# A change to a kernel

A Trainium2 kernel in raw Bass for eight cores. Each change is traced through the code before it is run; then its result is given, and at the end why.

## The inputs

From the reference program:

~~~python
kernel_name = 'mk_sandwich_d1_jaxref_2048_acc702'
def setup_inputs(seed: int = 0):
    np.random.seed(seed)
    _w = jnp.asarray
    def _L0_attn_setup():
        import jax, jax.numpy as jnp
        import numpy as np
        B, L, C, K = (4, 1024, 32, 64)
        key = jax.random.key(seed)
        k1, k2, k3, k4, k5 = jax.random.split(key, 5)
        scale = 1.0 / np.sqrt(K)
        return {'x': jax.random.normal(k1, (B, L, C * K), dtype=jnp.float32), 'Wqkv': jax.random.normal(k2, (C, K, 3 * K), dtype=jnp.float32) * scale, 'bqkv': jax.random.normal(k3, (C, 3 * K), dtype=jnp.float32) * 0.02, 'Wout': jax.random.normal(k4, (K, K), dtype=jnp.float32) * scale, 'bout': jax.random.normal(k5, (K,), dtype=jnp.float32) * 0.02}
    _L0_attn_in = _L0_attn_setup()
    def _L0_ffn_setup():
        import jax, jax.numpy as jnp
        import numpy as np
        DIM_IN = 2048
        DIM_HIDDEN = 8192
        key = jax.random.key(seed)
        k_x, k_g, k_u, k_d = jax.random.split(key, 4)
        s_in = 1.0 / np.sqrt(DIM_IN)
        s_hid = 1.0 / np.sqrt(DIM_HIDDEN)
        x = jax.random.normal(k_x, (4, 2048, DIM_IN), dtype=jnp.float32)
        w_gate = jax.random.uniform(k_g, (DIM_HIDDEN, DIM_IN), jnp.float32, -s_in, s_in)
        w_up = jax.random.uniform(k_u, (DIM_HIDDEN, DIM_IN), jnp.float32, -s_in, s_in)
        w_down = jax.random.uniform(k_d, (DIM_IN, DIM_HIDDEN), jnp.float32, -s_hid, s_hid)
        return {'x': x, 'w_gate': w_gate, 'w_up': w_up, 'w_down': w_down}
    _L0_ffn_in = _L0_ffn_setup()
    _d = {
        "L0_attn_x": _L0_attn_in["x"],
        "L0_attn_Wqkv": _L0_attn_in["Wqkv"],
        "L0_attn_bqkv": _L0_attn_in["bqkv"],
        "L0_attn_Wout": _L0_attn_in["Wout"],
        "L0_attn_bout": _L0_attn_in["bout"],
        "L0_ffn_w_gate": _L0_ffn_in["w_gate"],
        "L0_ffn_w_up": _L0_ffn_in["w_up"],
        "L0_ffn_w_down": _L0_ffn_in["w_down"],
    }
    _x0 = _d["L0_attn_x"]
    _d["L0_attn_x"] = jax.random.normal(jax.random.fold_in(jax.random.key(seed), 1), (4, 4096, 2048), dtype=_x0.dtype)
    del _x0
    return _d
~~~

## The kernel

This version passes the check below. Parts that the changes do not touch are left out, as marked.

~~~python
import numpy as np
import concourse.bass as bass
import concourse.mybir as mybir
from concourse.bass_utils import run_bass_kernel_spmd
F32 = mybir.dt.float32
BF16 = mybir.dt.bfloat16
AF = mybir.ActivationFunctionType
ALU = mybir.AluOpType
NCORES = 8
D = 2048
HID = 8192
TOK = 2048
T = 128
NC = TOK // T
W = 512
NW = TOK // W
# ... lines 17 to 23 stand in the diff
NR = 4
NCAST = 8
def atoms(g):
    s = g - FFN0
    if s < 0 or s >= 64 * NW:
        return []
    w, r = divmod(s, 64)
    return [(w, a) for a in range(3 * r // 2, 3 * (r + 1) // 2)]
def piece(a):
    if a < 32:
        return "gu", 0, a
    if a < 48:
        return "down", 0, a - 32
    if a < 80:
        return "gu", 1, a - 16
    return "down", 1, a - 80
def build_program():
    nc = bass.Bass("TRN2", target_bir_lowering=False)
    xH = nc.dram_tensor("xH", [TOK, D], F32, kind="ExternalInput").ap()
# ... lines 43 to 52 left out
    x2h = nc.dram_tensor("x2h", [TOK, D], BF16, kind="Internal").ap()
    xnh = nc.dram_tensor("xnh", [TOK, D], BF16, kind="Internal").ap()
    yT = nc.dram_tensor("yT", [D, TOK], F32, kind="ExternalOutput").ap()
    yv = yT.rearrange("(fp p) tok -> p fp tok", p=128)
    A_ = nc.alloc_sbuf_tensor
# ... lines 58 to 68 left out
    xb_sb = [A_(f"xb_sb{i}", [128, NFT * T], BF16) for i in range(NX)]
    sq_sb = A_("sq_sb", [128, NFT * T], BF16)
    xn1_sb = A_("xn1_sb", [128, NFT * T], BF16)
    es_sb = A_("es_sb", [128, NE * 4096], BF16)
    q_sb = [A_(f"q_sb{i}", [128, 16 * T], BF16) for i in range(2)]
    k_sb = [A_(f"k_sb{i}", [128, 32 * T], BF16) for i in range(2)]
    v_sb = [A_(f"v_sb{i}", [128, 16 * T], BF16) for i in range(2)]
# ... lines 76 to 79 left out
    ao_sb = A_("ao_sb", [128, NFT * T], BF16)
    a_sb = {n: A_(f"a_sb{n}", [128, T], BF16) for n in (1, 2, 3)}
    b_sb = {n: A_(f"b_sb{n}", [128, T], BF16) for n in (1, 2, 3)}
    mean_sb = A_("mean_sb", [128, T], F32)
    msq_sb = A_("msq_sb", [128, T], F32)
    var_sb = A_("var_sb", [128, T], F32)
    xn2_sb = A_("xn2_sb", [128, 4 * NFT * T], BF16)
    gated_sb = A_("gated_sb", [128, 32 * W], BF16)
    y2_sb = A_("y2_sb", [128, NFT * W], BF16)
    e1_sb = A_("e1_sb", [128, W], F32)
    m_sb = [A_(f"m_sb{i}", [128, W], BF16) for i in range(2)]
    sqw_sb = [A_(f"sqw_sb{i}", [128, W], BF16) for i in range(2)]
    x2s_sb = [A_(f"x2s_sb{i}", [128, W], BF16) for i in range(2)]
    outs_sb = A_("outs_sb", [128, W], F32)
    a4_sb = A_("a4_sb", [128, W], BF16)
    b4_sb = A_("b4_sb", [128, W], BF16)
    mean4_sb = A_("mean4_sb", [128, W], F32)
    P_ = nc.alloc_psum_tensor
    fps = [P_(f"fps{i}", [128, 512], F32) for i in range(4)]
    acc = [P_(f"acc{i}", [128, 512], F32) for i in range(2)]
    mps = [P_(f"mps{i}", [128, 512], F32) for i in range(2)]
    xn2v = xn2_sb.ap().rearrange("p (c f t) -> p c f t", c=4, f=NFT)
    aov = ao_sb.ap().rearrange("p (f t) -> p f t", f=NFT)
    def es(n):
        return es_sb.ap()[:, (n % NE) * 4096:(n % NE + 1) * 4096]
    S_ = nc.alloc_semaphore
    d_wq, d_wout, d_bias = S_("d_wq"), S_("d_wout"), S_("d_bias")
    d_x = [S_(f"d_x{i}") for i in range(NX)]
# ... lines 108 to 115 stand in the diff
    d_end = [S_(f"d_end{i}") for i in range(8)]
    p_st = {n: S_(f"p_st{n}") for n in (1, 2, 3)}
    p_qkv, p_acc, p_tile, p_st4 = S_("p_qkv"), S_("p_acc"), S_("p_tile"), S_("p_st4")
    a_sq = {n: S_(f"a_sq{n}") for n in (1, 2, 3)}
    a_rs = {n: S_(f"a_rs{n}") for n in (1, 2, 3)}
    a_qkv, a_ao, a_exp, a_rz = S_("a_qkv"), S_("a_ao"), S_("a_exp"), S_("a_rz")
    a_sig, a_y2, a_sq4, a_rs4 = S_("a_sig"), S_("a_y2"), S_("a_sq4"), S_("a_rs4")
    v_init = S_("v_init")
# ... lines 124 to 132 stand in the diff
        o = 2 * 4096 + 1024 * (dt % 8)
# ... lines 134 to 143 stand in the diff
                tensor.matmul(out=mps[bank].ap()[:, 0:T], lhsT=ones_sb.ap(),
                              rhs=src.ap()[:, ft * T:(ft + 1) * T],
                              start=(ft == 0), stop=(ft == NFT - 1), skip_group_check=True)
            tensor.wait_ge(a_sq[k], c + 1)
            for ft in range(NFT):
                mm = tensor.matmul(out=mps[bank].ap()[:, T:2 * T], lhsT=ones_sb.ap(),
                                   rhs=sq_sb.ap()[:, ft * T:(ft + 1) * T],
                                   start=(ft == 0), stop=(ft == NFT - 1), skip_group_check=True)
            mm.then_inc(p_st[k], 1)
        def in_stats(c):
            tensor.wait_ge(d_x[c % NX], x_count(c))
            if c == 0:
                tensor.wait_ge(v_init, 1)
            else:
                tensor.wait_ge(a_qkv, 8 * c)
            stats(1, c, xb_sb[c % NX], 0)
        def out_stats(c):
            tensor.wait_ge(a_ao, 4 * c + 4)
# ... lines 162 to 187 stand in the diff
                        cp, r0, r1, blk = 4 * u + i, 64 * b, 64 * b + 64, 16
                    else:
                        cp, r0, r1 = 8 * (u % 2) + 4 * b + i, 0, 128
                        blk = 0 if u < 6 else 32
                    mm = tensor.matmul(
                        out=mps[b].ap()[:, i * T:(i + 1) * T],
                        lhsT=wq_sb.ap()[r0:r1, (blk + cp) * 128:(blk + cp + 1) * 128],
                        rhs=xn1_sb.ap()[r0:r1, cp * T:(cp + 1) * T],
                        start=True, stop=True)
            mm.then_inc(p_qkv, 1)
        def accumulate(n):
            half, jj = n // 8, n % 8
            tensor.wait_ge(v_p, n + 1)
            if jj == 0:
                if n == 0:
                    tensor.wait_ge(d_wout, 16)
                else:
                    tensor.wait_ge(a_ao, 2 * half)
# ... lines 206 to 211 left out
                            lhsT=wout_sb.ap()[:, 64 * par:64 * par + 64],
                            rhs=pv[:, j, par, 8 * mh:8 * mh + 8, :],
                            start=(jj == 0 and j == 0), stop=(jj == 7 and j == 1),
                            tile_position=(0, 64 * par), skip_group_check=True)
            mm.then_inc(p_acc, 1)
        def stats4(w, dt):
            tensor.wait_ge(v_y2, 16 * w + dt + 1)
            tensor.matmul(out=fps[2].ap(), lhsT=ones_sb.ap(),
                          rhs=y2_sb.ap()[:, dt * W:(dt + 1) * W],
                          start=(dt == 0), stop=(dt == NFT - 1))
            tensor.wait_ge(a_sq4, 16 * w + dt + 1)
            tensor.matmul(out=fps[3].ap(), lhsT=ones_sb.ap(), rhs=sqw_sb[dt % 2].ap(),
                          start=(dt == 0), stop=(dt == NFT - 1)).then_inc(p_st4, 1)
        def gate_up(w, a, h):
            n = 64 * w + h
            fb = 2 * (h % 2)
            for i in range(2):
                t = 192 * w + 2 * a + i
# ... lines 230 to 237 stand in the diff
                    tensor.wait_ge(v_gated, n - 1)
                if h == 32:
                    tensor.wait_ge(a_y2, 16 * w + 15 + i)
                elif h == 0 and w > 0:
                    tensor.wait_ge(v_y2, 16 * (w - 1) + 15 + i)
                elif h == 1 and w > 0:
                    tensor.wait_ge(v_ln4, 4 * (w - 1) + 3)
                for ft in range(NFT):
                    mm = tensor.matmul(out=fps[fb + i].ap(),
                                       lhsT=ring_sb[t % NR].ap()[:, ft * 128:(ft + 1) * 128],
                                       rhs=xn2v[:, :, ft, :],
                                       start=(ft == 0), stop=(ft == NFT - 1))
                mm.then_inc(p_tile, 1)
        def down(w, a, hh, dt):
            for i in range(2):
                t = 192 * w + 2 * a + i
                tensor.wait_ge(d_ring[t % NR], 16 * (t // NR + 1))
                if i == 0:
                    if dt == 0:
                        tensor.wait_ge(v_gated, 64 * w + 32 * hh + 31)
                    elif dt >= 2 and hh == 0:
                        tensor.wait_ge(a_y2, 16 * w + dt - 1)
                    elif dt >= 2:
                        tensor.wait_ge(v_y2, 16 * w + dt - 1)
                for sh in range(16):
# ... lines 263 to 265 left out
                    mm = tensor.matmul(out=fps[dt % 2].ap(),
                                       lhsT=ring_sb[t % NR].ap()[:, sh * 128:(sh + 1) * 128],
                                       rhs=gated_sb.ap()[:, ht * W:(ht + 1) * W],
                                       start=(ht == 0), stop=(ht == 31))
                mm.then_inc(p_tile, 1)
# ... lines 271 to 273 left out
            kind, hh, i = piece(a)
            if kind == "gu":
                gate_up(w, a, i)
                if i == 0 and w > 0:
                    stats4(w - 1, 14)
                    stats4(w - 1, 15)
            else:
                down(w, a, hh, i)
        in_stats(0)
        for u in range(8):
            qkv(0, u)
        for g in range(NSTEP):
            c, k = divmod(g, 16)
            if 2 <= g < NOP + 2:
                accumulate(g - 2)
            at = atoms(g)
            if at:
                ffn(*at[0])
# ... lines 292 to 305 stand in the diff
        stats4(NW - 1, 14)
        stats4(NW - 1, 15)
    def dve_program(vector):
        vector.memset(ones_sb.ap(), 1.0).then_inc(v_init, 1)
        vector.memset(cst_sb.ap()[:, 0:1], EPS)
        vector.memset(cst_sb.ap()[:, 1:2], 1.0).then_inc(v_init, 1)
        def norm_math(k, c):
            sem, n0, bank = v_ln[k], 4 * c, 1 if k == 3 else 0
            vector.wait_ge(p_st[k], c + 1)
            vector.tensor_scalar_mul(out=mean_sb.ap(), in0=mps[bank].ap()[:, 0:T],
                                     scalar1=1.0 / D).then_inc(sem, 1)
            vector.wait_ge(sem, n0 + 1)
            vector.tensor_mul(out=msq_sb.ap(), in0=mean_sb.ap(), in1=mean_sb.ap()).then_inc(sem, 1)
            vector.wait_ge(sem, n0 + 2)
            vector.scalar_tensor_tensor(out=var_sb.ap(), in0=mps[bank].ap()[:, T:2 * T],
                                        scalar=1.0 / D, in1=msq_sb.ap(), op0=ALU.mult,
# ... lines 322 to 335 stand in the diff
            q = q_sb[c % 2].ap().rearrange("p (j t) -> p j t", j=16)[:, 2 * jj:2 * jj + 2, ts]
            k = k_sb[c % 2].ap().rearrange("p (e t) -> p e t", e=32)[:, :, ts]
            s = es(n).rearrange("p (j e t) -> p j e t", j=2, e=32)
            if n % 16 == 0:
                vector.wait_ge(a_qkv, 8 * c + 6)
            if n >= NE:
                vector.wait_ge(p_acc, n - NE + 1)
            vector.tensor_tensor(out=s, in0=q.unsqueeze(2).broadcast_to([128, 2, 32, 64]),
                                 in1=k.unsqueeze(1).broadcast_to([128, 2, 32, 64]),
                                 op=ALU.mult).then_inc(v_s, 1)
        def row_sums(n):
            e = es(n).rearrange("p (j x) -> p j x", j=2)
            z = zs_sb.ap().rearrange("p (j x) -> p j x", j=2)
            vector.wait_ge(a_exp, n + 1)
            vector.tensor_add(out=z, in0=e[:, :, 0:1024], in1=e[:, :, 1024:2048]).then_inc(v_z, 1)
            for i, ww in enumerate((512, 256, 128)):
                vector.wait_ge(v_z, 5 * n + 1 + i)
                vector.tensor_add(out=z[:, :, 0:ww], in0=z[:, :, 0:ww],
# ... lines 354 to 359 left out
        def weigh(n):
# ... lines 361 to 366 left out
            if n % 16 == 0:
                vector.wait_ge(a_qkv, 8 * c + 8)
# ... lines 369 to 374 left out
            vector.tensor_tensor(out=p, in0=p,
                                 in1=u.unsqueeze(2).broadcast_to([128, 2, 32, 64]),
                                 op=ALU.mult).then_inc(v_p, 1)
        def gated(w, h):
# ... lines 379 to 383 left out
            vector.wait_ge(p_tile, 192 * w + 2 * (h + 16 * (h // 32)) + 2)
            vector.wait_ge(v_t1, n + 1)
            if h == 32:
                vector.wait_ge(p_tile, 192 * w + 96)
            elif h == 0 and w > 0:
                vector.wait_ge(p_tile, 192 * w)
            vector.tensor_mul(out=gated_sb.ap()[:, hs * W:(hs + 1) * W],
                              in0=m_sb[pb].ap(), in1=fps[fb + 1].ap()).then_inc(v_gated, 1)
        def add_half(w, dt):
            y = y2_sb.ap()[:, dt * W:(dt + 1) * W]
            vector.wait_ge(p_tile, 192 * w + 160 + 2 * dt + 2)
            if dt == 0:
                vector.wait_ge(a_y2, 16 * w + 16)
            vector.tensor_add(out=y, in0=y, in1=fps[dt % 2].ap()).then_inc(v_y2, 1)
        def out_math(w):
            n0 = 4 * w
            vector.wait_ge(p_st4, 16 * w + 16)
            vector.tensor_scalar_mul(out=mean4_sb.ap(), in0=fps[2].ap(),
                                     scalar1=1.0 / D).then_inc(v_ln4, 1)
            vector.wait_ge(v_ln4, n0 + 1)
            vector.tensor_mul(out=e1_sb.ap(), in0=mean4_sb.ap(),
                              in1=mean4_sb.ap()).then_inc(v_ln4, 1)
            vector.wait_ge(v_ln4, n0 + 2)
            vector.scalar_tensor_tensor(out=e1_sb.ap(), in0=fps[3].ap(), scalar=1.0 / D,
                                        in1=e1_sb.ap(), op0=ALU.mult,
# ... lines 409 to 433 stand in the diff
                gated(w, i)
                if i == 0 and w > 0:
                    out_math(w - 1)
                elif i == 1 and w > 0:
                    out_shift(w - 1)
            elif hh == 1:
# ... lines 440 to 445 stand in the diff
            if k == 1 and c + 1 < NC:
# ... lines 447 to 454 stand in the diff
            if late:
                ffn(*late[0])
            if g < NOP:
                row_sums(g)
            if 1 <= g <= NOP:
                weigh(g - 1)
# ... lines 461 to 478 stand in the diff
            scalar.activation(out=sq_sb.ap(), in_=src.ap(), func=AF.Square).then_inc(a_sq[k], 1)
        def in_squares(c):
# ... lines 481 to 510 stand in the diff
            scalar.wait_ge(p_qkv, 8 * c + u + 1)
            if c == 0 and u == 0:
                scalar.wait_ge(d_bias, 64)
            if c >= 2:
                if u == 0:
                    scalar.wait_ge(v_s, 16 * (c - 1))
                elif u == 6:
                    scalar.wait_ge(v_u, 16 * (c - 1))
            for b in range(2):
                for i in range(4):
                    if u < 4:
                        e = 2 * (4 * u + i) + b
                        dst, bias, col = k_sb[c % 2], bk_sb, e
                    else:
                        cp = 8 * (u % 2) + 4 * b + i
                        dst, bias, col = (q_sb[c % 2], bq_sb, cp) if u < 6 else (v_sb[c % 2], bv_sb, cp)
                    op = scalar.activation(out=dst.ap()[:, col * T:(col + 1) * T],
                                           in_=mps[b].ap()[:, i * T:(i + 1) * T],
                                           func=AF.Identity, bias=bias.ap()[:, col:col + 1])
            op.then_inc(a_qkv, 1)
# ... lines 531 to 537 stand in the diff
                    in_=acc[mh].ap().rearrange("p (m t) -> p m t", m=8), func=AF.Identity,
                    bias=bo_sb.ap()[:, 0:1]).then_inc(a_ao, 1)
        def exps(n):
            scalar.wait_ge(v_s, n + 1)
            scalar.activation(out=es(n), in_=es(n), func=AF.Exp, scale=0.125).then_inc(a_exp, 1)
        def inv_z(n):
            scalar.wait_ge(v_z, 5 * n + 5)
            if n >= 2:
                scalar.wait_ge(v_u, n - 1)
            scalar.activation(out=rz_sb[n % 2].ap(), in_=zf_sb[n % 2].ap(),
                              func=AF.Ln).then_inc(a_rz, 1)
            scalar.wait_ge(a_rz, 2 * n + 1)
            scalar.activation(out=rz_sb[n % 2].ap(), in_=rz_sb[n % 2].ap(), func=AF.Exp,
                              scale=-1.0).then_inc(a_rz, 1)
        def sigmoid(w, h):
            n, pb, fb = 64 * w + h, h % 2, 2 * (h % 2)
            scalar.wait_ge(p_tile, 192 * w + 2 * (h + 16 * (h // 32)) + 1)
            if n >= 1:
                scalar.wait_ge(a_sig, 3 * n)
            if h == 1 and w > 0:
                scalar.wait_ge(a_rs4, 2 * w)
            scalar.activation(out=e1_sb.ap(), in_=fps[fb].ap(), func=AF.Exp,
                              scale=-1.0).then_inc(a_sig, 1)
            scalar.wait_ge(a_sig, 3 * n + 1)
            scalar.activation(out=e1_sb.ap(), in_=e1_sb.ap(), func=AF.Ln,
                              bias=1.0).then_inc(a_sig, 1)
            scalar.wait_ge(a_sig, 3 * n + 2)
            if n >= 2:
                scalar.wait_ge(v_gated, n - 1)
            scalar.activation(out=m_sb[pb].ap(), in_=e1_sb.ap(), func=AF.Exp,
                              scale=-1.0).then_inc(a_sig, 1)
# ... lines 569 to 575 stand in the diff
            scalar.wait_ge(v_y2, 16 * w + dt + 1)
            if 16 * w + dt >= 2:
                scalar.wait_ge(p_st4, 16 * w + dt - 1)
            scalar.activation(out=sqw_sb[dt % 2].ap(), in_=y2_sb.ap()[:, dt * W:(dt + 1) * W],
                              func=AF.Square).then_inc(a_sq4, 1)
        def rstd4(w):
            scalar.wait_ge(v_ln4, 4 * w + 3)
            scalar.activation(out=e1_sb.ap(), in_=e1_sb.ap(), func=AF.Ln,
# ... lines 584 to 590 stand in the diff
            kind, hh, i = piece(a)
            if kind == "gu":
                if i == 0 and w > 0:
                    out_squares4(w - 1, 15)
                sigmoid(w, i)
                if i == 0 and w > 0:
                    rstd4(w - 1)
            elif hh == 0:
                keep_half(w, i)
            elif i >= 1:
                out_squares4(w, i - 1)
        in_squares(0)
        rstd(1, 0)
        for u in range(8):
            qkv(0, u)
        exps(0)
        for g in range(NSTEP):
            c, k = divmod(g, 16)
            if k == 0 and c + 1 < NC:
                in_squares(c + 1)
            elif k == 1 and c + 1 < NC:
                rstd(1, c + 1)
            if 1 <= c <= NC:
                if k == 2:
# ... lines 615 to 626 stand in the diff
            if g < NOP:
                inv_z(g)
            if k == 1 and 1 <= c <= NC:
                attn_out(c - 1, 1)
# ... lines 631 to 639 stand in the diff
        out_squares4(NW - 1, 15)
        rstd4(NW - 1)
# ... lines 642 to 648 stand in the diff
            kind, hh, i = piece(t // 2)
            if kind == "gu":
                src = (wgT if t % 2 == 0 else wuT)[i * 128:(i + 1) * 128, :]
            else:
                r0 = ((2 * hh + t % 2) * 16 + i) * 128
                src = wdT[r0:r0 + 128, :]
            if t >= NCAST:
# ... lines 656 to 776 stand in the diff
            sync.dma_start(out=sb.ap(), in_=dr).then_inc(d_bias, 16)
        def tile(t):
            i = t % 192
            if t < 192:
                sync.wait_ge(d_cast[t % NCAST], 16 * (t // NCAST + 1))
            if t >= NR:
                sync.wait_ge(p_tile, t - NR + 1)
            sync.dma_start(out=ring_sb[t % NR].ap(),
# ... lines 785 to 803 stand in the diff
                    normed(w + 1, cl)
        sync.wait_ge(d_spill, 16 * NC)
        sync.wait_ge(p_acc, NOP)
        for i in range(4):
            c = NC - 4 + i
# ... lines 809 to 818 stand in the diff
            sync.wait_ge(d_end[i], 32)
    with nc.Block() as block:
        @block.tensor
        def _(tensor):
            pe_program(tensor)
        @block.vector
        def _(vector):
            dve_program(vector)
        @block.scalar
        def _(scalar):
            act_program(scalar)
        @block.gpsimd
        def _(gpsimd):
            pool_program(gpsimd)
        @block.sync
        def _(sync):
            sp_program(sync)
    return nc
_PROG = [None]
def _host_inputs(L0_attn_x, L0_attn_Wqkv, L0_attn_bqkv, L0_attn_Wout,
# ... lines 839 to 873 left out
    bq = np.ascontiguousarray(np.concatenate(
        [qpart[0::2].T, qpart[1::2].T], axis=0))
    bv = np.ascontiguousarray(np.concatenate(
        [vpart[0::2].T, vpart[1::2].T], axis=0))
    bk = np.ascontiguousarray(np.concatenate([kpart.T, kpart.T], axis=0))
# ... lines 879 to 881 left out
    for i in range(NCORES):
        xs = xt[i * TOK:(i + 1) * TOK]
        xHc = np.ascontiguousarray(
            xs.reshape(NC, T, NFT, 128).transpose(0, 3, 2, 1)
# ... lines 886 to 893 left out
def kernel(L0_attn_x, L0_attn_Wqkv, L0_attn_bqkv, L0_attn_Wout, L0_attn_bout,
# ... lines 895 to 901 left out
    parts = [np.asarray(r["yT"]).T for r in res.results]
    out = np.concatenate(parts, axis=0).reshape(4, 4096, D)
    return np.ascontiguousarray(out, dtype=np.float32)
~~~

## The check

Each version is built for the chip and then run in the instruction-level simulator with its race detector on. The run must end, and the outputs must be finite and agree with the reference within bounds. A version can fail by a data race, a semaphore race, a deadlock, NaN or inf, wrong values, a read of memory that it has not written, or a refusal by the build. The simulator fills memory that was never written with NaN and refuses most reads of bytes that still belong to an earlier tile.

## Change 1, to the kernel above

~~~diff
--- before.py
+++ after.py
@@ -17,7 +17,7 @@
 NFT = D // 128
 EPS = 1e-5
 NOP = 256
-FFN0 = 75
+FFN0 = 70
 NSTEP = FFN0 + 64 * NW
 NE = 4
 NX = 4
@@ -108,8 +108,8 @@
     d_cast = [S_(f"d_cast{i}") for i in range(NCAST)]
     d_ring = [S_(f"d_ring{i}") for i in range(NR)]
     d_spill = S_("d_spill")
-    d_stage = [S_(f"d_stage{i}") for i in range(4)]
-    d_xn2 = [S_(f"d_xn2{i}") for i in range(4)]
+    d_stage = [S_(f"d_stage{i}") for i in range(3)]
+    d_xn2 = [S_(f"d_xn2{i}") for i in range(3)]
     d_res = [S_(f"d_res{i}") for i in range(2)]
     d_out = S_("d_out")
     d_last = [S_(f"d_last{i}") for i in range(4)]
@@ -124,9 +124,8 @@
     v_ln = {n: S_(f"v_ln{n}") for n in (1, 2, 3)}
     v_s, v_z, v_u, v_p = S_("v_s"), S_("v_z"), S_("v_u"), S_("v_p")
     v_t1, v_gated, v_y2, v_ln4 = S_("v_t1"), S_("v_gated"), S_("v_y2"), S_("v_ln4")
-    v_fin = S_("v_fin")
-    g_xn1, g_x2, g_xn2, g_fin = S_("g_xn1"), S_("g_x2"), S_("g_xn2"), S_("g_fin")
-    g_end = S_("g_end")
+    v_xn1, v_x2, v_xn2 = S_("v_xn1"), S_("v_x2"), S_("v_xn2")
+    v_fin, v_end = S_("v_fin"), S_("v_end")
     def x_count(c):
         return 16 * (c // NX + 1)
     def end_slot(dt):
@@ -134,10 +133,8 @@
         return es_sb.ap()[:, o:o + 1024].bitcast(F32)
     def end_x2(dt):
         return es_sb.ap()[:, 0:2 * 4096].rearrange("p (c f t) -> p c f t", c=4, f=NFT)[:, :, dt, :]
-    def on_pool(dt):
-        return dt % 3 == 2
-    def end_count(dt):
-        return sum(on_pool(i) == on_pool(dt) for i in range(dt + 1))
+    def direct(c):
+        return c < 4 or c % 4 == 3
     def pe_program(tensor):
         def stats(k, c, src, bank):
             for ft in range(NFT):
@@ -162,26 +159,24 @@
             tensor.wait_ge(a_qkv, min(8 * (c + 2), 8 * NC))
             stats(3, c, ao_sb, 1)
         def res_stats(c):
-            tensor.wait_ge(g_x2, 3 * c + 3)
+            tensor.wait_ge(v_x2, 3 * c + 3)
             if c + 2 < NC:
-                tensor.wait_ge(a_qkv, 8 * (c + 2) + 1)
+                tensor.wait_ge(v_ln[1], 4 * (c + 2) + 3)
             elif c == NC - 1:
                 tensor.wait_ge(v_ln[2], 4 * (c - 1) + 3)
             stats(2, c, xb_sb[c % NX], 0)
         def qkv(c, u):
             if u == 0:
-                tensor.wait_ge(g_xn1, 2 * c + 2)
-                tensor.wait_ge(v_ln[1], 4 * c + 3)
+                tensor.wait_ge(v_xn1, 2 * c + 2)
                 if c == 0:
                     tensor.wait_ge(d_wq, 16)
                 elif c == 1:
                     tensor.wait_ge(a_qkv, 8)
                 else:
                     tensor.wait_ge(v_ln[3], 4 * (c - 2) + 3)
+                    tensor.wait_ge(v_ln[2], 4 * (c - 2) + 3)
             else:
                 tensor.wait_ge(a_qkv, 8 * c + u)
-                if u == 1 and c >= 2:
-                    tensor.wait_ge(v_ln[2], 4 * (c - 2) + 3)
             for i in range(4):
                 for b in range(2):
                     if u < 4:
@@ -230,8 +225,10 @@
                 tensor.wait_ge(d_ring[t % NR], 16 * (t // NR + 1))
                 if i == 0:
                     if h == 0:
-                        for cl in range(4):
-                            tensor.wait_ge(d_xn2[cl], 16 * (w + 1))
+                        if w > 0:
+                            for cl in range(3):
+                                tensor.wait_ge(d_xn2[cl], 16 * w)
+                        tensor.wait_ge(v_xn2, 2 * (4 * w + 4))
                     if n >= 2:
                         tensor.wait_ge(v_t1, n - 1)
                 elif n >= 2:
@@ -292,14 +289,12 @@
             if c + 1 < NC:
                 if k == 0:
                     in_stats(c + 1)
-                elif k == 5:
-                    qkv(c + 1, 0)
-                elif 8 <= k < 15:
+                elif 7 <= k < 15:
                     qkv(c + 1, k - 7)
             if 1 <= c <= NC:
                 if k == 2:
                     out_stats(c - 1)
-                elif k == 6:
+                elif k == 4:
                     res_stats(c - 1)
             if len(at) > 1:
                 ffn(*at[1])
@@ -322,14 +317,42 @@
                                         op1=ALU.subtract).then_inc(sem, 1)
         def norm_shift(k, c):
             vector.wait_ge(a_rs[k], 2 * c + 2)
-            if k == 1 and c > 0:
-                vector.wait_ge(g_xn1, 2 * c)
-            elif k == 3 and c > 0:
-                vector.wait_ge(g_x2, 3 * c)
-            elif k == 2 and c > 0:
-                vector.wait_ge(g_xn2, 2 * c)
             vector.tensor_mul(out=b_sb[k].ap(), in0=mean_sb.ap(),
                               in1=a_sb[k].ap()).then_inc(v_ln[k], 1)
+        def bc(t):
+            return t.ap().unsqueeze(1).broadcast_to([128, NFT, T])
+        def normed_in(c):
+            xb = xb_sb[c % NX].ap().rearrange("p (f t) -> p f t", f=NFT)
+            xn = xn1_sb.ap().rearrange("p (f t) -> p f t", f=NFT)
+            vector.wait_ge(d_x[c % NX], x_count(c))
+            if c >= 1:
+                vector.wait_ge(p_qkv, 8 * c)
+            vector.tensor_mul(out=xn, in0=xb, in1=bc(a_sb[1])).then_inc(v_xn1, 1)
+            vector.wait_ge(v_xn1, 2 * c + 1)
+            vector.wait_ge(v_ln[1], 4 * c + 4)
+            vector.tensor_sub(out=xn, in0=xn, in1=bc(b_sb[1])).then_inc(v_xn1, 1)
+        def residual(c):
+            xb = xb_sb[c % NX].ap().rearrange("p (f t) -> p f t", f=NFT)
+            vector.wait_ge(p_st[3], c + 1)
+            vector.tensor_mul(out=aov, in0=aov, in1=bc(a_sb[3])).then_inc(v_x2, 1)
+            vector.wait_ge(v_x2, 3 * c + 1)
+            vector.wait_ge(v_ln[3], 4 * c + 4)
+            vector.tensor_sub(out=aov, in0=aov, in1=bc(b_sb[3])).then_inc(v_x2, 1)
+            vector.wait_ge(v_x2, 3 * c + 2)
+            vector.tensor_add(out=xb, in0=xb, in1=aov).then_inc(v_x2, 1)
+        def normed_res(c):
+            xb = xb_sb[c % NX].ap().rearrange("p (f t) -> p f t", f=NFT)
+            if direct(c):
+                xn = xn2v[:, c % 4]
+                if c >= 4:
+                    vector.wait_ge(p_tile, 192 * (c // 4 - 1) + 160)
+            else:
+                xn = sq_sb.ap().rearrange("p (f t) -> p f t", f=NFT)
+                vector.wait_ge(p_st[2], c + 1)
+            vector.tensor_mul(out=xn, in0=xb, in1=bc(a_sb[2])).then_inc(v_xn2, 1)
+            vector.wait_ge(v_xn2, 2 * c + 1)
+            vector.wait_ge(v_ln[2], 4 * c + 4)
+            vector.tensor_sub(out=xn, in0=xn, in1=bc(b_sb[2])).then_inc(v_xn2, 1)
         def scores(n):
             c, half, jj = n // 16, n // 8 % 2, n % 8
             ts = slice(64 * half, 64 * half + 64)
@@ -409,25 +432,37 @@
                                         op1=ALU.subtract).then_inc(v_ln4, 1)
         def out_shift(w):
             vector.wait_ge(a_rs4, 2 * w + 2)
-            if w > 0:
-                vector.wait_ge(g_fin, 48 * w)
             vector.tensor_mul(out=b4_sb.ap(), in0=mean4_sb.ap(),
                               in1=a4_sb.ap()).then_inc(v_ln4, 1)
+        def final(w, dt):
+            n = 16 * w + dt
+            y = y2_sb.ap()[:, dt * W:(dt + 1) * W]
+            if dt == 0:
+                vector.wait_ge(v_ln4, 4 * w + 4)
+            vector.tensor_mul(out=y, in0=y, in1=a4_sb.ap()).then_inc(v_fin, 1)
+            vector.wait_ge(v_fin, 3 * n + 1)
+            vector.tensor_sub(out=y, in0=y, in1=b4_sb.ap()).then_inc(v_fin, 1)
+            vector.wait_ge(v_fin, 3 * n + 2)
+            vector.wait_ge(d_res[dt % 2], 16 * (n // 2 + 1))
+            if n >= 1:
+                vector.wait_ge(d_out, 16 * n)
+            vector.tensor_add(out=outs_sb.ap(), in0=x2s_sb[dt % 2].ap(),
+                              in1=y).then_inc(v_fin, 1)
         def last_tile(dt):
-            n0 = 3 * (end_count(dt) - 1)
             y = y2_sb.ap()[:, dt * W:(dt + 1) * W]
-            vector.tensor_mul(out=y, in0=y, in1=a4_sb.ap()).then_inc(v_fin, 1)
-            vector.wait_ge(v_fin, n0 + 1)
-            vector.tensor_sub(out=y, in0=y, in1=b4_sb.ap()).then_inc(v_fin, 1)
-            vector.wait_ge(v_fin, n0 + 2)
-            if dt < 2:
+            if dt == 0:
+                vector.wait_ge(v_ln4, 4 * NW)
                 for i in range(4):
                     vector.wait_ge(d_last[i], 16)
+            vector.tensor_mul(out=y, in0=y, in1=a4_sb.ap()).then_inc(v_end, 1)
+            vector.wait_ge(v_end, 3 * dt + 1)
+            vector.tensor_sub(out=y, in0=y, in1=b4_sb.ap()).then_inc(v_end, 1)
+            vector.wait_ge(v_end, 3 * dt + 2)
             if dt >= 8:
                 vector.wait_ge(d_end[dt % 8], 16)
             vector.tensor_add(out=end_slot(dt).rearrange("p (c t) -> p c t", c=4),
                               in0=y.rearrange("p (c t) -> p c t", c=4),
-                              in1=end_x2(dt)).then_inc(v_fin, 1)
+                              in1=end_x2(dt)).then_inc(v_end, 1)
         def ffn(w, a):
             kind, hh, i = piece(a)
             if kind == "gu":
@@ -440,6 +475,7 @@
                 add_half(w, i)
         norm_math(1, 0)
         norm_shift(1, 0)
+        normed_in(0)
         scores(0)
         for g in range(NSTEP):
             c, k = divmod(g, 16)
@@ -447,8 +483,12 @@
                 norm_math(1, c + 1)
             elif k == 3 and 1 <= c <= NC:
                 norm_math(3, c - 1)
-            elif k == 7 and 1 <= c <= NC:
+            elif k == 4 and 1 <= c <= NC:
+                residual(c - 1)
+            elif k == 5 and 1 <= c <= NC:
                 norm_math(2, c - 1)
+            elif k == 6 and 1 <= c <= NC:
+                normed_res(c - 1)
             if g + 1 < NOP:
                 scores(g + 1)
             late = atoms(g - 1)[1:]
@@ -461,18 +501,21 @@
             at = atoms(g)
             if at:
                 ffn(*at[0])
+            w, r = divmod(g - FFN0, 64)
+            if 1 <= w < NW and 4 <= r < 20:
+                final(w - 1, r - 4)
             if k == 1 and c + 1 < NC:
                 norm_shift(1, c + 1)
+                normed_in(c + 1)
             elif k == 3 and 1 <= c <= NC:
                 norm_shift(3, c - 1)
-            elif k == 7 and 1 <= c <= NC:
+            elif k == 5 and 1 <= c <= NC:
                 norm_shift(2, c - 1)
         ffn(*atoms(NSTEP - 1)[1])
         out_math(NW - 1)
         out_shift(NW - 1)
         for dt in range(NFT):
-            if not on_pool(dt):
-                last_tile(dt)
+            last_tile(dt)
     def act_program(scalar):
         scalar.wait_ge(v_init, 2)
         def squares(k, c, src):
@@ -481,30 +524,36 @@
             scalar.wait_ge(d_x[c % NX], x_count(c))
             if c >= 1:
                 scalar.wait_ge(p_st[1], c)
-            if c >= 3:
-                scalar.wait_ge(p_st[2], c - 2)
+            if c >= 2 and direct(c - 2):
+                scalar.wait_ge(p_st[2], c - 1)
+            elif c >= 2:
+                scalar.wait_ge(d_stage[(c - 2) % 4], 16 * ((c - 2) // 4))
             squares(1, c, xb_sb[c % NX])
         def out_squares(c):
             scalar.wait_ge(p_st[1], min(c + 3, NC))
-            if c >= 1:
-                scalar.wait_ge(p_st[2], c)
             scalar.wait_ge(a_ao, 4 * c + 4)
             squares(3, c, ao_sb)
         def res_squares(c):
-            scalar.wait_ge(g_x2, 3 * c + 3)
+            scalar.wait_ge(v_x2, 3 * c + 3)
+            scalar.dma_start(out=x2h[c * 128:(c + 1) * 128, :],
+                             in_=xb_sb[c % NX].ap()).then_inc(d_spill, 16)
             scalar.wait_ge(p_st[3], c + 1)
             squares(2, c, xb_sb[c % NX])
+        def stage(c):
+            scalar.wait_ge(v_xn2, 2 * c + 2)
+            scalar.dma_start(out=xnh[c * 128:(c + 1) * 128, :],
+                             in_=sq_sb.ap()).then_inc(d_stage[c % 4], 16)
         def rstd(k, c):
             scalar.wait_ge(v_ln[k], 4 * c + 3)
             scalar.activation(out=var_sb.ap(), in_=var_sb.ap(), func=AF.Ln,
                               bias=EPS).then_inc(a_rs[k], 1)
             scalar.wait_ge(a_rs[k], 2 * c + 1)
             if k == 1 and c > 0:
-                scalar.wait_ge(g_xn1, 2 * c)
+                scalar.wait_ge(v_xn1, 2 * c)
             elif k == 3 and c > 0:
-                scalar.wait_ge(g_x2, 3 * c)
+                scalar.wait_ge(v_x2, 3 * c)
             elif k == 2 and c > 0:
-                scalar.wait_ge(g_xn2, 2 * c)
+                scalar.wait_ge(v_xn2, 2 * c)
             scalar.activation(out=a_sb[k].ap(), in_=var_sb.ap(), func=AF.Exp,
                               scale=-0.5).then_inc(a_rs[k], 1)
         def qkv(c, u):
@@ -531,7 +580,7 @@
         def attn_out(c, half):
             scalar.wait_ge(p_acc, 16 * c + 8 * half + 8)
             if half == 0 and c > 0:
-                scalar.wait_ge(g_x2, 3 * c)
+                scalar.wait_ge(v_x2, 3 * c)
             for mh in range(2):
                 scalar.activation(
                     out=aov[:, 8 * mh:8 * mh + 8, 64 * half:64 * half + 64],
@@ -569,7 +618,7 @@
         def keep_half(w, dt):
             scalar.wait_ge(p_tile, 192 * w + 64 + 2 * dt + 2)
             if w > 0:
-                scalar.wait_ge(g_fin, 3 * (16 * (w - 1) + dt) + 3)
+                scalar.wait_ge(v_fin, 3 * (16 * (w - 1) + dt) + 3)
             scalar.activation(out=y2_sb.ap()[:, dt * W:(dt + 1) * W], in_=fps[dt % 2].ap(),
                               func=AF.Copy).then_inc(a_y2, 1)
         def out_squares4(w, dt):
@@ -584,7 +633,7 @@
                               bias=EPS).then_inc(a_rs4, 1)
             scalar.wait_ge(a_rs4, 2 * w + 1)
             if w > 0:
-                scalar.wait_ge(g_fin, 48 * w)
+                scalar.wait_ge(v_fin, 48 * w)
             scalar.activation(out=a4_sb.ap(), in_=e1_sb.ap(), func=AF.Exp,
                               scale=-0.5).then_inc(a_rs4, 1)
         def ffn(w, a):
@@ -615,12 +664,15 @@
                     out_squares(c - 1)
                 elif k == 3:
                     rstd(3, c - 1)
-                elif k == 6:
-                    res_squares(c - 1)
-                elif k == 7:
+                elif k == 5:
                     rstd(2, c - 1)
             if g + 1 < NOP:
                 exps(g + 1)
+            if 1 <= c <= NC:
+                if k == 4:
+                    res_squares(c - 1)
+                elif k == 6 and not direct(c - 1):
+                    stage(c - 1)
             at = atoms(g)
             if at:
                 ffn(*at[0])
@@ -631,9 +683,7 @@
             if k == 9 and c < NC:
                 attn_out(c, 0)
             if c + 1 < NC:
-                if k == 5:
-                    qkv(c + 1, 0)
-                elif 8 <= k < 15:
+                if 7 <= k < 15:
                     qkv(c + 1, k - 7)
             if len(at) > 1:
                 ffn(*at[1])
@@ -642,7 +692,8 @@
     def pool_program(gpsimd):
         def load_x(c):
             if c >= NX:
-                gpsimd.wait_ge(d_stage[c % 4], 16 * (c // 4))
+                gpsimd.wait_ge(d_spill, 16 * (c - NX + 1))
+                gpsimd.wait_ge(v_xn2, 2 * (c - NX + 1))
             gpsimd.dma_start(out=xb_sb[c % NX].ap(),
                              in_=xH[c * 128:(c + 1) * 128, :]).then_inc(d_x[c % NX], 16)
         def cast(t):
@@ -656,121 +707,38 @@
                 gpsimd.wait_ge(d_cast[t % NCAST], 16 * (t // NCAST))
             gpsimd.dma_start(out=wc[t * 128:(t + 1) * 128, :],
                              in_=src).then_inc(d_cast[t % NCAST], 16)
-        def bc(t):
-            return t.ap().unsqueeze(1).broadcast_to([128, NFT, T])
-        def normed_in(c):
-            xb = xb_sb[c % NX].ap().rearrange("p (f t) -> p f t", f=NFT)
-            xn = xn1_sb.ap().rearrange("p (f t) -> p f t", f=NFT)
-            gpsimd.wait_ge(a_rs[1], 2 * c + 2)
-            gpsimd.wait_ge(d_x[c % NX], x_count(c))
-            if c >= 1:
-                gpsimd.wait_ge(p_qkv, 8 * c)
-            gpsimd.tensor_tensor(out=xn, in0=xb, in1=bc(a_sb[1]), op=ALU.mult).then_inc(g_xn1, 1)
-            gpsimd.wait_ge(g_xn1, 2 * c + 1)
-            gpsimd.wait_ge(v_ln[1], 4 * c + 4)
-            gpsimd.tensor_tensor(out=xn, in0=xn, in1=bc(b_sb[1]),
-                                 op=ALU.subtract).then_inc(g_xn1, 1)
-        def residual(c):
-            xb = xb_sb[c % NX].ap().rearrange("p (f t) -> p f t", f=NFT)
-            gpsimd.wait_ge(a_rs[3], 2 * c + 2)
-            gpsimd.wait_ge(p_st[3], c + 1)
-            gpsimd.tensor_tensor(out=aov, in0=aov, in1=bc(a_sb[3]), op=ALU.mult).then_inc(g_x2, 1)
-            gpsimd.wait_ge(g_x2, 3 * c + 1)
-            gpsimd.wait_ge(v_ln[3], 4 * c + 4)
-            gpsimd.tensor_tensor(out=aov, in0=aov, in1=bc(b_sb[3]),
-                                 op=ALU.subtract).then_inc(g_x2, 1)
-            gpsimd.wait_ge(g_x2, 3 * c + 2)
-            gpsimd.tensor_tensor(out=xb, in0=xb, in1=aov, op=ALU.add).then_inc(g_x2, 1)
-            gpsimd.wait_ge(g_x2, 3 * c + 3)
-            gpsimd.dma_start(out=x2h[c * 128:(c + 1) * 128, :],
-                             in_=xb_sb[c % NX].ap()).then_inc(d_spill, 16)
-        def normed_res(c):
-            xb = xb_sb[c % NX].ap().rearrange("p (f t) -> p f t", f=NFT)
-            gpsimd.wait_ge(a_rs[2], 2 * c + 2)
-            gpsimd.wait_ge(p_st[2], c + 1)
-            gpsimd.wait_ge(d_spill, 16 * (c + 1))
-            gpsimd.tensor_tensor(out=xb, in0=xb, in1=bc(a_sb[2]), op=ALU.mult).then_inc(g_xn2, 1)
-            gpsimd.wait_ge(g_xn2, 2 * c + 1)
-            gpsimd.wait_ge(v_ln[2], 4 * c + 4)
-            gpsimd.tensor_tensor(out=xb, in0=xb, in1=bc(b_sb[2]),
-                                 op=ALU.subtract).then_inc(g_xn2, 1)
-            gpsimd.wait_ge(g_xn2, 2 * c + 2)
-            gpsimd.dma_start(out=xnh[c * 128:(c + 1) * 128, :],
-                             in_=xb_sb[c % NX].ap()).then_inc(d_stage[c % 4], 16)
         def fetch_res(w, dt):
             n = 16 * w + dt
             if n >= 2:
-                gpsimd.wait_ge(g_fin, 3 * (n - 2) + 3)
+                gpsimd.wait_ge(v_fin, 3 * (n - 2) + 3)
+            else:
+                gpsimd.wait_ge(d_spill, 16 * 4)
             src = x2h[w * W:(w + 1) * W, dt * 128:(dt + 1) * 128].rearrange("(c p) t -> p c t", p=128)
             gpsimd.dma_start(out=x2s_sb[dt % 2].ap().rearrange("p (c t) -> p c t", c=4),
                              in_=src).then_inc(d_res[dt % 2], 16)
-        def final(w, dt):
-            n = 16 * w + dt
-            y = y2_sb.ap()[:, dt * W:(dt + 1) * W]
-            if dt == 0:
-                gpsimd.wait_ge(v_ln4, 4 * w + 4)
-            gpsimd.tensor_tensor(out=y, in0=y, in1=a4_sb.ap(), op=ALU.mult).then_inc(g_fin, 1)
-            gpsimd.wait_ge(g_fin, 3 * n + 1)
-            gpsimd.tensor_tensor(out=y, in0=y, in1=b4_sb.ap(), op=ALU.subtract).then_inc(g_fin, 1)
-            gpsimd.wait_ge(g_fin, 3 * n + 2)
-            gpsimd.wait_ge(d_res[dt % 2], 16 * (n // 2 + 1))
-            if n >= 1:
-                gpsimd.wait_ge(d_out, 16 * n)
-            gpsimd.tensor_tensor(out=outs_sb.ap(), in0=x2s_sb[dt % 2].ap(), in1=y,
-                                 op=ALU.add).then_inc(g_fin, 1)
-            gpsimd.wait_ge(g_fin, 3 * n + 3)
+        def write_out(w, dt):
+            gpsimd.wait_ge(v_fin, 3 * (16 * w + dt) + 3)
             gpsimd.dma_start(out=yv[:, dt:dt + 1, w * W:(w + 1) * W],
                              in_=outs_sb.ap().unsqueeze(1)).then_inc(d_out, 16)
-        def last_tile(dt):
-            n0 = 3 * (end_count(dt) - 1)
-            y = y2_sb.ap()[:, dt * W:(dt + 1) * W]
-            if n0 == 0:
-                gpsimd.wait_ge(v_ln4, 4 * NW)
-                for i in range(4):
-                    gpsimd.wait_ge(d_last[i], 16)
-            gpsimd.tensor_tensor(out=y, in0=y, in1=a4_sb.ap(), op=ALU.mult).then_inc(g_end, 1)
-            gpsimd.wait_ge(g_end, n0 + 1)
-            gpsimd.tensor_tensor(out=y, in0=y, in1=b4_sb.ap(), op=ALU.subtract).then_inc(g_end, 1)
-            gpsimd.wait_ge(g_end, n0 + 2)
-            if dt >= 8:
-                gpsimd.wait_ge(d_end[dt % 8], 16)
-            gpsimd.tensor_tensor(out=end_slot(dt).rearrange("p (c t) -> p c t", c=4),
-                                 in0=y.rearrange("p (c t) -> p c t", c=4), in1=end_x2(dt),
-                                 op=ALU.add).then_inc(g_end, 1)
         load_x(0)
         gpsimd.dma_start(out=wq_sb.ap(), in_=wqkv_d).then_inc(d_wq, 16)
         load_x(1)
         gpsimd.dma_start(out=wout_sb.ap(), in_=wout_d).then_inc(d_wout, 16)
-        load_x(2)
-        load_x(3)
-        normed_in(0)
-        done = 8
-        for t in range(done):
+        x_after = {8: 2, 20: 3, 52: 4, 88: 5, 120: 6, 152: 7, 180: 8}
+        for t in range(192):
             cast(t)
-        for g in range(NSTEP):
-            c, k = divmod(g, 16)
-            if k == 2 and c + 1 < NC:
-                normed_in(c + 1)
-            if 1 <= c <= NC:
-                if k == 4:
-                    residual(c - 1)
-                elif k == 8:
-                    normed_res(c - 1)
-                elif k == 10 and c + 3 < NC:
-                    load_x(c + 3)
-            for _ in range(1 if g < FFN0 else 2):
-                if done < 192:
-                    cast(done)
-                    done += 1
-            w, r = divmod(g - FFN0, 64)
-            if 1 <= w < NW:
-                if 4 <= r < 20:
-                    final(w - 1, r - 4)
-                if 2 <= r < 18:
-                    fetch_res(w - 1, r - 2)
-        for dt in range(NFT):
-            if on_pool(dt):
-                last_tile(dt)
+            if t in x_after:
+                load_x(x_after[t])
+        for w in range(1, NW):
+            for c in range(4 * w + 5, min(4 * w + 7, NC)):
+                load_x(c)
+            fetch_res(w - 1, 0)
+            for dt in range(NFT):
+                if dt + 1 < NFT:
+                    fetch_res(w - 1, dt + 1)
+                write_out(w - 1, dt)
+            for c in range(4 * w + 7, min(4 * w + 9, NC)):
+                load_x(c)
         gpsimd.wait_ge(d_out, 16 * 16 * (NW - 1))
     def sp_program(sync):
         for sb, dr in ((bq_sb, bq_d), (bk_sb, bk_d), (bv_sb, bv_d), (bo_sb, bo_d)):
@@ -785,19 +753,14 @@
                            in_=wc[i * 128:(i + 1) * 128, :]).then_inc(d_ring[t % NR], 16)
         def normed(w, cl):
             c = 4 * w + cl
-            if w > 0:
-                sync.wait_ge(p_tile, 192 * (w - 1) + 160)
-            sync.wait_ge(d_stage[cl], 16 * (w + 1))
+            sync.wait_ge(p_tile, 192 * (w - 1) + 160)
+            sync.wait_ge(d_stage[cl], 16 * w)
             sync.dma_start(out=xn2_sb.ap()[:, cl * 2048:(cl + 1) * 2048],
                            in_=xnh[c * 128:(c + 1) * 128, :]).then_inc(d_xn2[cl], 16)
         for t in range(NR):
             tile(t)
-        for cl in range(4):
-            normed(0, cl)
         for t in range(NR, 192 * NW):
             w, i = divmod(t, 192)
-            if i == 0:
-                normed(w, 3)
             tile(t)
             if i == 160 + NR and w + 1 < NW:
                 for cl in range(3):
@@ -809,10 +772,7 @@
             sync.dma_start(out=es_sb.ap()[:, i * 2048:(i + 1) * 2048],
                            in_=x2h[c * 128:(c + 1) * 128, :]).then_inc(d_last[i], 16)
         for dt in range(NFT):
-            if on_pool(dt):
-                sync.wait_ge(g_end, 3 * end_count(dt))
-            else:
-                sync.wait_ge(v_fin, 3 * end_count(dt))
+            sync.wait_ge(v_end, 3 * dt + 3)
             sync.dma_start(out=yv[:, dt:dt + 1, (NW - 1) * W:NW * W],
                            in_=end_slot(dt).unsqueeze(1)).then_inc(d_end[dt % 8], 16)
         for i in range(8):
~~~

### Trace

**Step 1. The diff in order.**
- Constants: `FFN0` 75 to 70, so `NSTEP` is 70 + 256 = 326.
- Semaphores: `d_stage` and `d_xn2` shrink to 3. The `g_*` names go; `v_xn1`, `v_x2`, `v_xn2` and `v_end` come. `on_pool` and `end_count` give way to `direct(c)`.
- PE: `res_stats` moves from k=6 to k=4. `qkv(c+1, 0)` moves from k=5 to k=7. The `qkv` and `gate_up` waits change.
- DVE: `normed_in`, `residual`, `normed_res` and `final` arrive from Pool. `last_tile` becomes whole. Outputs are `xn1_sb`, `ao_sb`, `xb_sb`, `xn2_sb`, `sq_sb`, `y2_sb`, `outs_sb`, and in `last_tile` also `es_sb`.
- ACT: `in_squares` gets new waits, `out_squares` loses one, and `res_squares` moves to k=4 with a spill DMA. `stage` is new at k=6. `rstd(2)` moves to k=5.
- Pool: only casts, loads, residual fetches and output writes remain.
- SP: `normed` runs only for w ≥ 1 and cl 0 to 2, and the end waits use `v_end`.

**Step 2. Indices of the shortened lists.**
`direct(c)` is true for c = 0, 1, 2, 3, 7, 11, 15. `stage(c)` runs for the others, so `c % 4` is 0, 1 or 2 and `d_stage` with three entries suffices. In `in_squares`, `d_stage[(c - 2) % 4]` is reached only where c-2 is not direct, so its index is also 0 to 2. SP's `for cl in range(3)` and PE's `for cl in range(3)` fit `d_xn2`. No index error.

**Step 3. The direct writes into `xn2_sb`.**
Do they land in time for the first gate/up matmul? `normed_res(c-1)` runs at k=6 of DVE step 16c+6: c-1 = 3 at g=70, which is `FFN0`; 7 at g=134; 15 at g=262. These are the steps where windows 0, 1 and 3 begin. PE waits `v_xn2` ≥ 2·(4w+4), that is 8, 16 and 32. On DVE the call stands before `gated`, so DVE does not first wait on PE's new tile. For c=7 the overwrite waits `p_tile` ≥ 160, which is atom 79, reached at r=53. This place closes by `tensor.wait_ge(v_xn2, 2 * (4 * w + 4))`.

**Step 4. First trips of the attention front end, g = 0 to 15.**
The prelude: ACT runs `in_squares(0)`, which with c=0 takes neither branch, then `rstd(1, 0)`. PE runs `in_stats(0)`. DVE runs `norm_math(1, 0)`, `norm_shift(1, 0)` and `normed_in(0)`, giving `v_xn1` = 2. PE `qkv(0, 0)` waits `v_xn1` ≥ 2 and proceeds.

At g=0 ACT calls `in_squares(1)`: c=1 needs `p_st[1]` ≥ 1, already given. `c >= 2` is false. At g=1 `rstd(1, 1)` waits `v_xn1` ≥ 2, met. DVE `normed_in(1)` waits `p_qkv` ≥ 8, met once `qkv(0, 7)` is done. PE `qkv(1, 0)` at g=7 waits `v_xn1` ≥ 4, met. ACT's matching `qkv(1, u)` stands at the same k. The front end reaches g=16.

**Step 5. ACT at g=16.**
Here `c, k = divmod(16, 16)` gives c=1, k=0, and `if k == 0 and c + 1 < NC: in_squares(c + 1)` calls `in_squares(2)`. Its body now holds

`if c >= 2 and direct(c - 2): scalar.wait_ge(p_st[2], c - 1)`

With c=2, `direct(0)` is true because 0 < 4, so ACT waits for `p_st[2]` ≥ 1. Which instruction raises it to 1? Only `stats(2, c, ...)`, through `mm.then_inc(p_st[k], 1)`, and that is called from `res_stats`. The PE loop calls `res_stats(c - 1)` at k=4, with `1 <= c <= NC`, so `res_stats(0)` is at g=20.

Could PE reach and finish it while ACT stands at g=16? Inside `stats` the second half has `tensor.wait_ge(a_sq[k], c + 1)`, which is `a_sq[2]` ≥ 1. `a_sq[2]` is incremented only in `squares(2, c, ...)`, called by ACT's `res_squares(c)`. ACT calls `res_squares(c - 1)` at k=4, so `res_squares(0)` is at ACT's g=20, four steps behind the wait that it must release. ACT takes its instructions in program order: the Trainium skill's PSUM page describes the ScalarE queue as strict FIFO, and a wait holds what follows it.

So the chain is: ACT's `in_squares(2)` waits on PE's `stats(2, 0)`, which waits on ACT's `res_squares(0)`, which comes after `in_squares(2)`. It is a cycle.

**Step 6. Is that cycle opened by another path?**
`p_st[2]` starts at zero, and no other printed line increments it. `stats(1, ...)` and `stats(3, ...)` raise `p_st[1]` and `p_st[3]`. `a_sq[2]` likewise has one source. The removed line is telling about the order: `if c >= 3: scalar.wait_ge(p_st[2], c - 2)` made `in_squares(3)` at g=32 wait for `p_st[2]` ≥ 1, produced by `res_stats(0)` at g=22. Block c's input squares come before block c-2's residual squares, in the same group of sixteen steps, so c-3 is the last block whose residual work precedes `in_squares(c)`. The new count names c-2, one block too late. The earlier k for `res_stats` (4 instead of 6) does not help, since `in_squares` stays at k=0.

PE itself stops even sooner: at g=18 `out_stats(0)` needs `a_sq[3]` from `out_squares(0)`, which ACT issues at k=2, also behind the blocked wait. DVE stops too: at g=16 it can issue `scores(17)`, but `row_sums(17)` needs `exps(17)`, which ACT issues after the blocked call. Nothing else frees ACT.

**Step 7. The other branch of the same wait.**
For c=6, c-2=4 is not direct, so ACT would wait `d_stage[0]` ≥ 16 at g=80. `stage(4)` is issued by ACT itself at g=86. That would hang as well, by the same offset of one block, had the run come so far.

**Step 8. Remaining places, briefly.**
`residual` and `normed_in` use SBUF operands with `broadcast_to` inputs on DVE, all at partition 0, so the Trainium skill's Vector page raises no quadrant objection. The x reload by Pool waits `d_spill` and `v_xn2`. The reload of `xb_sb` for blocks at or beyond `NX` also follows `res_stats` only indirectly, but that lies past the hang. Pool's `fetch_res(0, 0)` waits `d_spill` ≥ 64, also never reached. `last_tile` waits `v_ln4` ≥ 16 and `d_last`, consistent with SP.

**Step 9. Weighing.**
The front end runs until g=16 on every schedule, and there ACT waits for a semaphore whose increment depends on its own later instruction. No timing avoids it, and it precedes every FFN access and output. A race reported earlier is possible only in what the engines run before they stop, where the new DVE writes of `xn1_sb` are held by `p_qkv` from block 1 on and read after `v_xn1`. The forecast is a hang.

Verdict before the run: it deadlocks (chance of passing: 2 in 100).

### Result

The version deadlocked.

~~~text
DeadlockException: Deadlock detected!
simulate(): machine quiescent with 5 timeline(s) still parked — deadlock:
  Core 0: ACT waits for PE, PE waits for ACT.
  Core 0: ACT is stuck at I-26690 (EventSemaphore, just before kernel.py:522): p_st2 (Sem142) is 0 and must be >= 1. PE I-540 (Matmult, kernel.py:146) would add 1, but comes 123 instructions after I-417, where PE is stuck; 15 more instructions would add to it.
  Core 0: PE is stuck at I-417 (EventSemaphore, just before kernel.py:146): a_sq1 (Sem148) is 2 and must be >= 3. ACT I-26691 (Activation, kernel.py:522) would add 1, but comes 1 instruction after I-26690, where ACT is stuck; 13 more instructions would add to it.
  Core 0: SP is stuck at I-32985 (EventSemaphore, just before kernel.py:752): p_tile (Sem146) is 0 and must be >= 1. PE I-1551 (Matmult, kernel.py:243) would add 1, but comes 1134 instructions after I-417, where PE is stuck; 767 more instructions would add to it.
  Core 0: DVE is stuck at I-19555 (EventSemaphore, just before kernel.py:310): p_st1 (Sem141) is 2 and must be >= 3. PE I-433 (Matmult, kernel.py:146) would add 1, but comes 16 instructions after I-417, where PE is stuck; 13 more instructions would add to it.
  Core 0: PL is stuck at I-32463 (EventSemaphore, just before kernel.py:697): d_spill (Sem119) is 0 and must be >= 16. ACT I-26738 (DMACopy, kernel.py:538) would add 16, but comes 48 instructions after I-26690, where ACT is stuck; 15 more instructions would add to it.
~~~

## Trying a fix

Steps 5 to 7 found it: I-26690 (p_st2 0, needs 1) is in_squares(2)'s wait, I-417 (a_sq1) PE's. The counts must name block c-3. The same sq_sb slip leaves out_squares(14) unguarded against stage(13); spills sharing d_spill also need ordering.

~~~diff
--- before.py
+++ after.py
@@ -525,15 +525,19 @@
             if c >= 1:
                 scalar.wait_ge(p_st[1], c)
-            if c >= 2 and direct(c - 2):
-                scalar.wait_ge(p_st[2], c - 1)
-            elif c >= 2:
-                scalar.wait_ge(d_stage[(c - 2) % 4], 16 * ((c - 2) // 4))
+            if c >= 3 and direct(c - 3):
+                scalar.wait_ge(p_st[2], c - 2)
+            elif c >= 3:
+                scalar.wait_ge(d_stage[(c - 3) % 4], 16 * ((c - 3) // 4))
             squares(1, c, xb_sb[c % NX])
         def out_squares(c):
             scalar.wait_ge(p_st[1], min(c + 3, NC))
+            if c + 2 >= NC:
+                scalar.wait_ge(d_stage[(c - 1) % 4], 16 * ((c - 1) // 4))
             scalar.wait_ge(a_ao, 4 * c + 4)
             squares(3, c, ao_sb)
         def res_squares(c):
             scalar.wait_ge(v_x2, 3 * c + 3)
+            if c >= 1:
+                scalar.wait_ge(d_spill, 16 * c)
             scalar.dma_start(out=x2h[c * 128:(c + 1) * 128, :],
                              in_=xb_sb[c % NX].ap()).then_inc(d_spill, 16)
~~~

Each new wait names work that ACT issued, or PE finished, in the preceding group of sixteen steps, so the cycle opens. The last two out_squares calls wait for 48 on d_stage[1] and d_stage[2], the third increments. Each spill follows the previous one's completion, so Pool's d_spill counts cannot be filled by a later spill. The remaining risk is a race or a value fault in the relocated DVE work, or in left-out lines, that the hang hid. Chance of passing: 84 in 100.

The patched version passed the check.

The pass confirms that counts naming block c-3 open the cycle; the patched version was not run on a chip. It cures the fault and keeps the move to DVE. The run tested neither the two `out_squares` waits nor the `d_spill` wait alone, so the run does not prove either necessary. With the latter, ACT holds its later work until the preceding block's spill has landed.

## Why change 1 failed

The deciding rule is that an engine's program is in order, so a wait cannot be met by an increment that needs a later instruction of the same engine. The strict FIFO queues in the Trainium skill's PSUM page agree, so a chip would hang too. Before the change, `if c >= 3` with count `c - 2` protected these lines, since it named residual work of the preceding group.

The trace in hindsight. Step 5 decided it; its wait and cycle are real, though the message names the shorter loop through `in_stats(2)`. Step 6 is false twice. "PE itself stops even sooner: at g=18": PE stops at g=16. "`row_sums(17)` needs `exps(17)`" as DVE's stop: DVE is held earlier, in `norm_math(1, 2)`. Step 7's second cycle recounts correctly but was not run; the patched version lacks it. Step 9's "it precedes every FFN access" is false: Pool stands at `load_x(4)`, after `cast(52)`, and SP at `tile(4)`, so FFN weight casts and four ring loads were issued without waiting for ACT.

Step 8 passed over two places that the try guarded, on the strength of the code and not of a message. `out_squares(14)` overwrites `sq_sb` with no wait for the DMA of `stage(13)`, since no `in_squares` stands between. The spills share one `d_spill`, and nothing ordered block 1's spill after the completion of block 0's, or after Pool's wait for 16 in `load_x(4)`, which counts only block 0's. The indirect order that it noted for the `xb_sb` reload suffices: `v_xn2` rises only after DVE's `norm_math(2, c)` has seen `p_st[2]`.

To carry over. When a change shifts the block index or count in a wait that guards a reused buffer, write down the loop step of the wait and of its producer on each engine, and confirm that the producer does not need a later instruction of the waiting engine. Then check the last blocks, where the call that carried the wait no longer runs.
